# Layer-0 attention: pairing the two heads' probability transposes into one DMA per query block, with the ring, its waits and the value-matmul lag resized to match

A Trainium2 kernel in raw Bass, reviewed for correctness before it was run.

## The reference

~~~python
import numpy as np
import jax
import jax.numpy as jnp
def _softmax(x, axis=-1):
    return jax.nn.softmax(x, axis=axis)
def _gelu(x):
    return jax.nn.gelu(x, approximate=True)
def _silu(x):
    return jax.nn.silu(x)
def _sigmoid(x):
    return jax.nn.sigmoid(x)
def _layernorm(x, axis=-1, eps=1e-05):
    m = jnp.mean(x, axis=axis, keepdims=True)
    v = jnp.var(x, axis=axis, keepdims=True)
    return (x - m) / jnp.sqrt(v + eps)
def _scatter_add(tgt, idx, src, axis=0):
    return tgt.at[idx].add(src)
def _segment_sum(src, seg, n):
    return jax.ops.segment_sum(src, seg, n)
kernel_name = 'mk_sandwich_d2_jaxref_r8_08216d'
def setup_inputs(seed: int=0):
    np.random.seed(seed)
    _w = jnp.asarray
    def _L0_attn_setup():
        import jax, jax.numpy as jnp
        import numpy as np
        B, S, D = (2, 256, 256)
        H = 16
        HD = D // H
        key = jax.random.key(seed)
        k1, k2, k3, k4, k5 = jax.random.split(key, 5)
        x = jax.random.normal(k1, (B, S, D), dtype=jnp.bfloat16)
        W_qkv = (jax.random.normal(k2, (D, 3 * D), dtype=jnp.float32) * (1.0 / np.sqrt(D))).astype(jnp.bfloat16)
        b_qkv = (jax.random.normal(k3, (3 * D,), dtype=jnp.float32) * 0.02).astype(jnp.bfloat16)
        W_out = (jax.random.normal(k4, (D, D), dtype=jnp.float32) * (1.0 / np.sqrt(D))).astype(jnp.bfloat16)
        b_out = (jax.random.normal(k5, (D,), dtype=jnp.float32) * 0.02).astype(jnp.bfloat16)
        return {'x': x, 'W_qkv': W_qkv, 'b_qkv': b_qkv, 'W_out': W_out, 'b_out': b_out}
    _L0_attn_in = _L0_attn_setup()
    def _L0_ffn_setup():
        import jax, jax.numpy as jnp
        import numpy as np
        TOP_K = 4
        NUM_EXPERTS = 16
        key = jax.random.key(seed)
        ks = jax.random.split(key, 6)
        B, S, H, I, E = (2, 128, 256, 224, NUM_EXPERTS)
        return {'x': jax.random.normal(ks[0], (B, S, H), dtype=jnp.float32), 'router_w': jax.random.normal(ks[1], (E, H), dtype=jnp.float32) * 0.02, 'expert_bias': jnp.zeros((E,), dtype=jnp.float32), 'gate_proj': jax.random.normal(ks[2], (E, H, I), dtype=jnp.float32) * 0.02, 'up_proj': jax.random.normal(ks[3], (E, H, I), dtype=jnp.float32) * 0.02, 'down_proj': jax.random.normal(ks[4], (E, I, H), dtype=jnp.float32) * 0.02}
    _L0_ffn_in = _L0_ffn_setup()
    def _L1_attn_setup():
        import jax, jax.numpy as jnp
        import numpy as np
        B, S, D = (2, 256, 256)
        H = 32
        HD = D // H
        def _forgetting_attn(x, Wq, Wk, Wv, Wf, bf, Wo):
            b, s, _ = x.shape
            q = (x @ Wq.T).reshape(b, s, H, HD)
            k = (x @ Wk.T).reshape(b, s, H, HD)
            v = (x @ Wv.T).reshape(b, s, H, HD)
            f = jax.nn.log_sigmoid((x @ Wf.T + bf).astype(jnp.float32))
            c = jnp.cumsum(f, axis=1)
            scale = 1.0 / np.sqrt(HD)
            scores = jnp.einsum('bihd,bjhd->bhij', q, k) * scale
            scores = scores + (c[:, :, None, :] - c[:, None, :, :]).transpose(0, 3, 1, 2)
            causal = jnp.tril(jnp.ones((s, s), dtype=bool))
            scores = jnp.where(causal[None, None], scores, -jnp.inf)
            p = jax.nn.softmax(scores, axis=-1)
            o = jnp.einsum('bhij,bjhd->bihd', p, v).reshape(b, s, D)
            return o @ Wo.T
        key = jax.random.key(seed)
        ks = jax.random.split(key, 7)
        s = 1.0 / np.sqrt(D)
        return {'hidden_states': jax.random.normal(ks[0], (B, S, D), dtype=jnp.float32), 'Wq': jax.random.normal(ks[1], (D, D), dtype=jnp.float32) * s, 'Wk': jax.random.normal(ks[2], (D, D), dtype=jnp.float32) * s, 'Wv': jax.random.normal(ks[3], (D, D), dtype=jnp.float32) * s, 'Wf': jax.random.normal(ks[4], (H, D), dtype=jnp.float32) * s, 'bf': jax.random.normal(ks[5], (H,), dtype=jnp.float32) * 0.1, 'Wo': jax.random.normal(ks[6], (D, D), dtype=jnp.float32) * s}
    _L1_attn_in = _L1_attn_setup()
    def _L1_ffn_setup():
        import jax, jax.numpy as jnp
        import numpy as np
        HIDDEN = 256
        INTER = 1024
        B, S = (4, 128)
        def _qmatmul(x, w_int8, scale):
            y = jnp.einsum('bsh,ho->bso', x, w_int8.astype(x.dtype))
            return y * scale
        key = jax.random.key(seed)
        ks = jax.random.split(key, 7)
        x = jax.random.normal(ks[0], (B, S, HIDDEN), dtype=jnp.float32)
        w_gate = jax.random.randint(ks[1], (HIDDEN, INTER), -128, 128, dtype=jnp.int32).astype(jnp.int8)
        w_up = jax.random.randint(ks[2], (HIDDEN, INTER), -128, 128, dtype=jnp.int32).astype(jnp.int8)
        w_down = jax.random.randint(ks[3], (INTER, HIDDEN), -128, 128, dtype=jnp.int32).astype(jnp.int8)
        s_gate = jax.random.uniform(ks[4], (INTER,), dtype=jnp.float32) * 0.02 + 0.001
        s_up = jax.random.uniform(ks[5], (INTER,), dtype=jnp.float32) * 0.02 + 0.001
        s_down = jax.random.uniform(ks[6], (HIDDEN,), dtype=jnp.float32) * 0.02 + 0.001
        return {'x': x, 'w_gate': w_gate, 'w_up': w_up, 'w_down': w_down, 's_gate': s_gate, 's_up': s_up, 's_down': s_down}
    _L1_ffn_in = _L1_ffn_setup()
    _d = {'L0_attn_x': _L0_attn_in['x'], 'L0_attn_W_qkv': _L0_attn_in['W_qkv'], 'L0_attn_b_qkv': _L0_attn_in['b_qkv'], 'L0_attn_W_out': _L0_attn_in['W_out'], 'L0_attn_b_out': _L0_attn_in['b_out'], 'L0_ffn_router_w': _L0_ffn_in['router_w'], 'L0_ffn_expert_bias': _L0_ffn_in['expert_bias'], 'L0_ffn_gate_proj': _L0_ffn_in['gate_proj'], 'L0_ffn_up_proj': _L0_ffn_in['up_proj'], 'L0_ffn_down_proj': _L0_ffn_in['down_proj'], 'L1_attn_Wq': _L1_attn_in['Wq'], 'L1_attn_Wk': _L1_attn_in['Wk'], 'L1_attn_Wv': _L1_attn_in['Wv'], 'L1_attn_Wf': _L1_attn_in['Wf'], 'L1_attn_bf': _L1_attn_in['bf'], 'L1_attn_Wo': _L1_attn_in['Wo'], 'L1_ffn_w_gate': _L1_ffn_in['w_gate'], 'L1_ffn_w_up': _L1_ffn_in['w_up'], 'L1_ffn_w_down': _L1_ffn_in['w_down'], 'L1_ffn_s_gate': _L1_ffn_in['s_gate'], 'L1_ffn_s_up': _L1_ffn_in['s_up'], 'L1_ffn_s_down': _L1_ffn_in['s_down']}
    _x0 = _d['L0_attn_x']
    _d['L0_attn_x'] = jax.random.normal(jax.random.fold_in(jax.random.key(seed), 1), (2, 1024, 256), dtype=_x0.dtype)
    del _x0
    return _d
def reference(L0_attn_x, L0_attn_W_qkv, L0_attn_b_qkv, L0_attn_W_out, L0_attn_b_out, L0_ffn_router_w, L0_ffn_expert_bias, L0_ffn_gate_proj, L0_ffn_up_proj, L0_ffn_down_proj, L1_attn_Wq, L1_attn_Wk, L1_attn_Wv, L1_attn_Wf, L1_attn_bf, L1_attn_Wo, L1_ffn_w_gate, L1_ffn_w_up, L1_ffn_w_down, L1_ffn_s_gate, L1_ffn_s_up, L1_ffn_s_down):
    def _L0_attn_ref(x, W_qkv, b_qkv, W_out, b_out):
        import jax, jax.numpy as jnp
        import numpy as np
        B, S, D = (2, 256, 256)
        H = 16
        HD = D // H
        n_batch, n_tokens, _ = x.shape
        qkv = x @ W_qkv + b_qkv
        q, k, v = jnp.split(qkv, 3, axis=-1)
        q_h = q.reshape(n_batch, n_tokens, H, HD).transpose(0, 2, 1, 3)
        k_h = k.reshape(n_batch, n_tokens, H, HD).transpose(0, 2, 1, 3)
        v_h = v.reshape(n_batch, n_tokens, H, HD).transpose(0, 2, 1, 3)
        scale = jnp.asarray(np.sqrt(HD), dtype=x.dtype)
        coef = jnp.einsum('bhqd,bhkd->bhqk', q_h, k_h) / scale
        causal = jnp.tril(jnp.ones((n_tokens, n_tokens), dtype=bool))
        coef = jnp.where(causal[None, None], coef, jnp.asarray(-jnp.inf, dtype=coef.dtype))
        attn = jax.nn.softmax(coef, axis=-1)
        att_h = jnp.einsum('bhqk,bhkd->bhqd', attn, v_h)
        att = att_h.transpose(0, 2, 1, 3).reshape(n_batch, n_tokens, D)
        return att @ W_out + b_out
    def _L0_ffn_ref(x, router_w, expert_bias, gate_proj, up_proj, down_proj):
        import jax, jax.numpy as jnp
        import numpy as np
        TOP_K = 4
        NUM_EXPERTS = 16
        logits = jnp.einsum('bsh,eh->bse', x, router_w) + expert_bias
        scores = jax.nn.softmax(logits, axis=-1)
        top_w, top_idx = jax.lax.top_k(scores, TOP_K)
        top_w = top_w / jnp.sum(top_w, axis=-1, keepdims=True)
        g = jnp.einsum('bsh,khe->bske', x, gate_proj)
        u = jnp.einsum('bsh,khe->bske', x, up_proj)
        act = jax.nn.silu(g) * u
        out = jnp.einsum('bske,keh->bskh', act, down_proj)
        sel = jnp.take_along_axis(out, top_idx[..., None], axis=2)
        return jnp.sum(sel * top_w[..., None], axis=2)
    def _L1_attn_ref(hidden_states, Wq, Wk, Wv, Wf, bf, Wo):
        import jax, jax.numpy as jnp
        import numpy as np
        B, S, D = (2, 256, 256)
        H = 32
        HD = D // H
        def _forgetting_attn(x, Wq, Wk, Wv, Wf, bf, Wo):
            b, s, _ = x.shape
            q = (x @ Wq.T).reshape(b, s, H, HD)
            k = (x @ Wk.T).reshape(b, s, H, HD)
            v = (x @ Wv.T).reshape(b, s, H, HD)
            f = jax.nn.log_sigmoid((x @ Wf.T + bf).astype(jnp.float32))
            c = jnp.cumsum(f, axis=1)
            scale = 1.0 / np.sqrt(HD)
            scores = jnp.einsum('bihd,bjhd->bhij', q, k) * scale
            scores = scores + (c[:, :, None, :] - c[:, None, :, :]).transpose(0, 3, 1, 2)
            causal = jnp.tril(jnp.ones((s, s), dtype=bool))
            scores = jnp.where(causal[None, None], scores, -jnp.inf)
            p = jax.nn.softmax(scores, axis=-1)
            o = jnp.einsum('bhij,bjhd->bihd', p, v).reshape(b, s, D)
            return o @ Wo.T
        return _forgetting_attn(hidden_states, Wq, Wk, Wv, Wf, bf, Wo)
    def _L1_ffn_ref(x, w_gate, w_up, w_down, s_gate, s_up, s_down):
        import jax, jax.numpy as jnp
        import numpy as np
        HIDDEN = 256
        INTER = 1024
        B, S = (4, 128)
        def _qmatmul(x, w_int8, scale):
            y = jnp.einsum('bsh,ho->bso', x, w_int8.astype(x.dtype))
            return y * scale
        gate = jax.nn.silu(_qmatmul(x, w_gate, s_gate))
        up = _qmatmul(x, w_up, s_up)
        fuse = gate * up
        return _qmatmul(fuse, w_down, s_down)
    x = L0_attn_x
    x = x + _layernorm(_L0_attn_ref(_layernorm(x, axis=-1), L0_attn_W_qkv, L0_attn_b_qkv, L0_attn_W_out, L0_attn_b_out), axis=-1)
    x = x + _layernorm(_L0_ffn_ref(_layernorm(x, axis=-1), L0_ffn_router_w, L0_ffn_expert_bias, L0_ffn_gate_proj, L0_ffn_up_proj, L0_ffn_down_proj), axis=-1)
    x = x + _layernorm(_L1_attn_ref(_layernorm(x, axis=-1), L1_attn_Wq, L1_attn_Wk, L1_attn_Wv, L1_attn_Wf, L1_attn_bf, L1_attn_Wo), axis=-1)
    x = x + _layernorm(_L1_ffn_ref(_layernorm(x, axis=-1), L1_ffn_w_gate, L1_ffn_w_up, L1_ffn_w_down, L1_ffn_s_gate, L1_ffn_s_up, L1_ffn_s_down), axis=-1)
    return x
_drawn_inputs = setup_inputs
def setup_inputs(seed=0):
    import zlib
    import numpy as np
    out = dict(_drawn_inputs(seed))
    spreads = {'L0_ffn_expert_bias': (0.0, 0.1)}
    factors = {'L1_attn_bf': 2.934}
    for name, (base, spread) in spreads.items():
        noise = np.random.default_rng([zlib.crc32(name.encode()), seed]).standard_normal(out[name].shape)
        drawn = base * np.exp(spread * noise) if base else spread * noise
        out[name] = jnp.asarray(drawn.astype(out[name].dtype))
    for name, factor in factors.items():
        out[name] = (out[name] * factor).astype(out[name].dtype)
    return out
~~~

## The kernel before

This version passed the check below.

Parts that the change does not touch are left out, as marked.

~~~python
from contextlib import ExitStack
import concourse.bass as bass
from concourse import mybir
ALU = mybir.AluOpType
ACT = mybir.ActivationFunctionType
F32 = mybir.dt.float32
BF16 = mybir.dt.bfloat16
I8 = mybir.dt.int8
I32 = mybir.dt.int32
P = 128
B = 2
S = 1024
D = 256
T = B * S // P
TB = S // P
KC = D // P
EPS = 1e-5
E = 16
TOPK = 4
I0 = 224
IC = I0 // 2
I1 = 1024
FC = I1 // P
GT = 4
NG = T // GT
H1 = 32
MASKED = -1e30
TILES = 79
HI = 80
RIDE = 8
OUT = 4
CHOICES = TOPK * T
PER = 8
U32 = mybir.dt.uint32
class Core:
# ... lines 36 to 42 left out
    def sb(self, name, shape, dt):
        return self.ctx.enter_context(self.nc.sbuf_tensor(f"{self.tag}_{name}", shape, dt))
    def ps(self, name, shape, dt):
        return self.ctx.enter_context(self.nc.psum_tensor(f"{self.tag}_{name}", shape, dt))
    def sem(self, name):
        s = Core.semaphores.enter_context(self.nc.semaphore(f"{self.tag}_{name}_{Core.age}"))
# ... lines 49 to 144 left out
def normalise(nc, tag, x, xT=None, ident=None, dt=None, res=None):
    with ExitStack() as ctx:
# ... lines 147 to 151 left out
        if xT is not None:
            per = 4 if dt == BF16 else 2
            second = Norm(nc, Core(nc, ctx, tag + "n"), dt == BF16)
            xn = c.sb("xn", [P, T, D], dt)
            turned = c.ps("turned", [P, 2, KC, per, P], dt)
            turn_done, copied = (c.sem(n) for n in ("turn_done", "copied"))
        block = ctx.enter_context(nc.Block())
# ... lines 159 to 165 left out
        def _(dve):
            if res is not None:
# ... lines 168 to 172 left out
                for t in range(T + 1):
                    if t < T:
                        if first.rounded:
                            first.tile(dve, t, y[:, t, :], yn[:, t, :])
# ... lines 177 to 185 left out
                for t in range(T):
                    second.count(t, x)
            if xT is not None:
                second.scales(dve)
                for t in range(T):
                    second.tile(dve, t, x[:, t, :], xn[:, t, :])
        if xT is not None:
            @block.tensor
            def _(pe):
                for g in range(T // per):
                    pe.wait_ge(second.normed, per * (g + 1))
                    if g >= 2:
                        pe.wait_ge(copied, g - 1)
                    for k in range(KC):
                        for i in range(per):
                            last = nc.tensor.transpose(turned[:, g % 2, k, i, :],
                                                       xn[:, per * g + i, k * P:(k + 1) * P], ident[:])
                    last.then_inc(turn_done, 1)
        @block.scalar
        def _(act):
            if res is not None and not first.rounded:
                for t in range(T):
                    first.tile_on_act(act, t, y[:, t, :], yn[:, t, :])
            if xT is not None:
                for g in range(T // per):
                    act.wait_ge(turn_done, g + 1)
                    nc.scalar.copy(xT[:, :, g * per * P:(g + 1) * per * P],
                                   turned[:, g % 2].rearrange("p k i n -> p k (i n)")).then_inc(copied, 1)
                act.wait_ge(copied, T // per)
def qkv0(nc, xT, w, b, bv, q_rows, k_rows, v_units):
    hd, heads = 16, 16
    with ExitStack() as ctx:
        c = Core(nc, ctx, "qkv0")
        w_sb = c.sb("w", [P, KC, 3 * D], BF16)
        b_sb = c.sb("b", [P, 2 * KC], BF16)
        bq = c.sb("bq", [P, 2 * KC], F32)
        bv_sb = c.sb("bv", [P, D], BF16)
        qk = c.sb("qk", [P, 2 * KC, B * S], BF16)
        raw = c.sb("raw", [P, 4, 512], BF16)
        vraw = c.sb("vraw", [P, 2, D], BF16)
        acc = c.ps("acc", [P, 4, 512], F32)
        vacc = c.ps("vacc", [P, 2, 512], F32)
        names = ("loaded", "bias_ready", "acc_ready", "raw_ready", "qk_ready", "v_acc", "vraw_ready", "v_ready", "stored")
        loaded, bias_ready, acc_ready, raw_ready, qk_ready, v_acc, vraw_ready, v_ready, stored = (c.sem(n) for n in names)
        block = ctx.enter_context(nc.Block())
        @block.sync
        def _(sp):
            sp.dma_start(w_sb[:], w.rearrange("(k p) n -> p k n", p=P)).then_inc(loaded, 16)
            sp.dma_start(b_sb[:], b[0:2 * D].rearrange("(c p) -> p c", p=P), allow_slow_non_contiguous=True).then_inc(loaded, 16)
            sp.dma_start(bv_sb[:], bv[0:1, :].broadcast_to([P, D])).then_inc(loaded, 16)
            for ch in range(2 * KC):
                rows = (q_rows if ch < KC else k_rows)
                for s in range(B):
                    sp.wait_ge(qk_ready, 4 * ch + 2 * s + 2)
                    sp.dma_start(rows[s * D + (ch % KC) * P:s * D + (ch % KC + 1) * P, :],
                                 qk[:, ch, s * S:(s + 1) * S]).then_inc(stored, 16)
            sp.wait_ge(stored, 16 * 2 * KC * B)
        @block.tensor
        def _(pe):
            pe.wait_ge(loaded, 48)
            for ch in range(2 * KC):
                for n in range(4):
                    i = 4 * ch + n
                    if i >= 4:
                        pe.wait_ge(raw_ready, i - 3)
                    for k in range(KC):
                        last = nc.tensor.matmul(acc[:, i % 4, :], w_sb[:, k, ch * P:(ch + 1) * P],
                                                xT[:, k, n * 512:(n + 1) * 512], start=(k == 0), stop=(k == KC - 1))
                    last.then_inc(acc_ready, 1)
            for t in range(T):
                if t >= 2:
                    pe.wait_ge(vraw_ready, t - 1)
                for k in range(KC):
                    last = nc.tensor.matmul(vacc[:, t % 2, 0:D], xT[:, k, t * P:(t + 1) * P],
                                            w_sb[:, k, 2 * D:3 * D], start=(k == 0), stop=(k == KC - 1))
                last.then_inc(v_acc, 1)
        @block.scalar
        def _(act):
            for i in range(8 * KC):
                act.wait_ge(acc_ready, i + 1)
                if i >= 4:
                    act.wait_ge(qk_ready, i - 3)
                nc.scalar.mul(raw[:, i % 4, :], acc[:, i % 4, :], 0.25 if i // 4 < KC else 1.0).then_inc(raw_ready, 1)
            for t in range(T):
                act.wait_ge(v_acc, t + 1)
                if t >= 2:
                    act.wait_ge(v_ready, t - 1)
                nc.scalar.copy(vraw[:, t % 2, :], vacc[:, t % 2, 0:D]).then_inc(vraw_ready, 1)
        @block.vector
        def _(dve):
            dve.wait_ge(loaded, 48)
            nc.vector.tensor_scalar(bq[:, 0:KC], b_sb[:, 0:KC], 0.25, None, ALU.mult).then_inc(bias_ready, 1)
            nc.vector.tensor_copy(bq[:, KC:2 * KC], b_sb[:, KC:2 * KC]).then_inc(bias_ready, 1)
            dve.wait_ge(bias_ready, 2)
            for i in range(8 * KC):
                ch = i // 4
                dve.wait_ge(raw_ready, i + 1)
                nc.vector.tensor_scalar(qk[:, ch, (i % 4) * 512:(i % 4 + 1) * 512], raw[:, i % 4, :], bq[:, ch:ch + 1],
                                        None, ALU.add).then_inc(qk_ready, 1)
            for t in range(T):
                dve.wait_ge(vraw_ready, t + 1)
                u0 = (t // TB) * (heads // 2)
                nc.vector.tensor_tensor(
                    out=v_units[:, u0:u0 + heads // 2, t % TB, :],
                    in0=vraw[:, t % 2, :].rearrange("p (u d) -> p u d", d=2 * hd),
                    in1=bv_sb[:, :].rearrange("p (u d) -> p u d", d=2 * hd), op=ALU.add).then_inc(v_ready, 1)
            dve.wait_ge(v_ready, T)
RING = 4
HW = 32
SLOTS = 3
SIDE = S // 2
ORDER = (1, 2, 5, 6, 7, 4, 3, 0)
POS = tuple(ORDER.index(qb) for qb in range(TB))
def columns_of(kb):
    at = [POS[qb] for qb in range(kb, TB)]
    return min(at) * P, (max(at) + 1) * P
FIRST_HEAD = (1, 3, 5, 6, 10, 11, 14, 15, 18, 19, 22, 23)
def row_chunks():
    own = []
    for qb in (0, 7, 1, 6, 2, 5, 3, 4):
        own += [(qb, lo, min(512, (qb + 1) * P - lo)) for lo in range(0, (qb + 1) * P, 512)]
    pieces = [iter(own), iter(own)]
    heads = [0 if i in FIRST_HEAD else 1 for i in range(2 * len(own))]
    return [(qb, h, lo, w) for h in heads for qb, lo, w in (next(pieces[h]),)]
CHUNKS = row_chunks()
NC = len(CHUNKS)
TURN = "turn"
def exp_groups():
    return [(kb, (h,)) for kb in range(TB // 2) for h in range(2)] + [(kb, (0, 1)) for kb in range(TB // 2, TB)]
GROUPS = exp_groups()
NGR = len(GROUPS)
GR = 6
VALUES = {1: (0,), 3: (1,), 5: (2,), 7: (3,), 9: (4, 5), 10: (6, 7)}
LATER = ((12, 13), (14, 15), (16, 17), (18, 19), (20, 21), (22, 23),
         (0, 1), (2, 3), (TURN,), (4, 5, 6), (7, 8, 9), (10, 11))
def row_entries(units):
    out = [(0, c) for c in range(NC // 2)]
    for u in range(-1, units):
        for slot in LATER:
            for what in slot:
                to = u + 1 if what == TURN or what >= NC // 2 else u + 2
                if to < units:
                    out.append((to, what))
    return out
def stairs():
    out = []
    for blk in range(TB):
        edges = (0, 43, 86) if blk < 3 else (0, 64)
        out += [(blk * P + lo, blk * P + hi, (blk + 1) * P) for lo, hi in zip(edges, edges[1:])]
    return out
STAIRS = len(stairs())
def items():
    out, at = [], 0
    for qb in range(TB):
        for h in range(2):
            out.append((qb, h, at))
            at += (qb + 1) * P
    return out, at
ITEMS, COLS = items()
NI = len(ITEMS)
TURNED = 8
LAG = 5
def rounded_attention(nc, units, hd, q_rows, k_rows, v_units, att, mask, ident_b, middle, gate, up, wparts):
    with ExitStack() as ctx:
        c = Core(nc, ctx, "a0")
        q_sb = c.sb("q", [P, 2, S], BF16)
        k_sb = c.sb("k", [P, 2, S], BF16)
        v_sb = c.sb("v", [P, 2, TB, 2 * hd], BF16)
        rows = c.sb("rows", [P, 2, COLS], BF16)
        unread = c.sb("unread", [P, 2, S], BF16)
        turned_sb = c.sb("turned_sb", [P, TURNED, TB, P], BF16)
        mx = c.sb("mx", [P, 2, NI], BF16)
        total = c.sb("total", [P, 2, NI], F32)
        totb = c.sb("totb", [P, 2, NI], BF16)
        inv = c.sb("inv", [P, 2, NI], F32)
        raw = c.sb("raw", [P, 2, KC, 2, I0], F32)
        rest = c.sb("rest", [P, KC, 2 * I0], F32)
        sc = c.ps("sc", [P, 3, 2, 512], F32)
        o = c.ps("o", [P, 2, 512], F32)
        split_done = c.sem("split_done")
        raw_loaded = (c.sem("raw_loaded0"), c.sem("raw_loaded1"))
        names = ("sc_ready", "maxed", "less_max", "exp_done", "summed", "inv_ready", "p_ready", "pv_done", "o_copied", "v_ready")
        (sc_ready, maxed, less_max, exp_done, summed, inv_ready, p_ready, pv_done, o_copied,
         v_ready) = (c.sem(n) for n in names)
        turned = [c.sem(f"turned{i}") for i in range(TURNED)]
        qk_loaded = (c.sem("qk_loaded0"), c.sem("qk_loaded1"))
        mid = middle(Core(nc, ctx, "mid"), sc, o, rows[:, (units - 2) % 2])
        block = ctx.enter_context(nc.Block())
        total_items = units * NI
        @block.sync
        def _(sp):
            def load(u):
                for h in range(2):
                    at = u * (2 * hd) + h * hd
                    sp.dma_start(q_sb[32 * h:32 * h + hd, u % 2], q_rows[at:at + hd, :]).then_inc(qk_loaded[u % 2], 16)
                    sp.dma_start(k_sb[32 * h:32 * h + hd, u % 2], k_rows[at:at + hd, :]).then_inc(qk_loaded[u % 2], 16)
            load(0)
            load(1)
            mid.load(sp)
            for u in range(units):
                if u + 2 < units:
                    sp.wait_ge(sc_ready, NI * (u + 1))
                    load(u + 2)
                for e, (qb, h, at) in enumerate(ITEMS):
                    n = NI * u + e
                    sp.wait_ge(p_ready, n + 1)
                    if n >= TURNED:
                        sp.wait_ge(pv_done, n - TURNED + 1)
                    sp.dma_start_transpose(turned_sb[:, n % TURNED, 0:qb + 1, :],
                                           rows[:, u % 2, at:at + (qb + 1) * P]).then_inc(turned[n % TURNED], 16)
            mid.store(sp)
        @block.tensor
        def _(pe):
            def scores(n):
                u, (qb, h, _) = n // NI, ITEMS[n % NI]
                if n % NI == 0:
                    pe.wait_ge(qk_loaded[u % 2], 64 * (u // 2 + 1))
                if n >= 3:
                    pe.wait_ge(maxed, n - 2)
                for lo in range(0, (qb + 1) * P, 512):
                    w = min(512, (qb + 1) * P - lo)
                    last = nc.tensor.matmul(sc[:, n % 3, lo // 512, 0:w],
                                            q_sb[32 * h:32 * h + hd, u % 2, qb * P:(qb + 1) * P],
                                            k_sb[32 * h:32 * h + hd, u % 2, lo:lo + w], start=True, stop=True)
                last.then_inc(sc_ready, 1)
            def values(n):
                u, (qb, h, _) = n // NI, ITEMS[n % NI]
                if n % NI == 0:
                    pe.wait_ge(v_ready, u + 1)
                    if u >= 2:
                        pe.wait_ge(o_copied, u - 1)
                pe.wait_ge(turned[n % TURNED], 16 * (n // TURNED + 1))
                for kb in range(qb + 1):
                    last = nc.tensor.matmul(o[:, u % 2, (2 * qb + h) * hd:(2 * qb + h + 1) * hd],
                                            turned_sb[:, n % TURNED, kb, :], v_sb[:, u % 2, kb, h * hd:(h + 1) * hd],
                                            start=(kb == 0), stop=(kb == qb))
                last.then_inc(pv_done, 1)
            for n in range(NI):
                scores(n)
            for n in range(total_items + LAG):
                if n + NI < total_items:
                    scores(n + NI)
                if n >= LAG:
                    values(n - LAG)
                if n - LAG == total_items - NI - 1:
                    pe.wait_ge(maxed, total_items)
                    mid.turn_att(pe, 0)
                    mid.turn_att(pe, 1)
                if n - LAG == total_items - NI + 3:
                    mid.project(pe, 0)
                if n - LAG == total_items - NI + 7:
                    mid.project(pe, 1)
            pe.wait_ge(o_copied, units)
            mid.turn_att(pe, 2)
            mid.project(pe, 2)
            mid.turn_att(pe, 3)
            mid.project(pe, 3)
            for g in range(NG):
                mid.turn_x(pe, g)
                mid.route(pe, g)
        @block.scalar
        def _(act):
            def exp(n):
                u, (qb, h, at) = n // NI, ITEMS[n % NI]
                row = rows[:, u % 2, at:at + (qb + 1) * P]
                act.wait_ge(less_max, n + 1)
                nc.scalar.activation(row, row, ACT.Exp).then_inc(exp_done, 1)
            def total_of(n):
                u, e = n // NI, n % NI
                qb, h, at = ITEMS[e]
                w = (qb + 1) * P
                act.wait_ge(exp_done, n + 1)
                if n >= 2:
                    act.wait_ge(summed, n - 1)
                nc.scalar.activation(unread[:, n % 2, 0:w], rows[:, u % 2, at:at + w], ACT.Copy,
                                     accum_out=total[:, u % 2, e:e + 1]).then_inc(summed, 1)
            def finish(u):
                act.wait_ge(pv_done, NI * (u + 1))
                nc.scalar.copy(att[:, :, u * (2 * hd):(u + 1) * (2 * hd)],
                               o[:, u % 2, 0:TB * 2 * hd].rearrange("p (q d) -> p q d", q=TB)).then_inc(o_copied, 1)
            def load_expert(e):
                if e >= 2:
                    act.wait_ge(split_done, 4 * (e - 1))
                for i, w in enumerate((gate, up)):
                    act.dma_start(raw[:, e % 2, :, i, :], w[e].rearrange("(k p) i -> p k i", p=P)).then_inc(raw_loaded[e % 2], 16)
            load_expert(0)
            load_expert(1)
            for n in range(total_items):
                if n % NI == NI - 2 and n // NI + 2 < E:
                    load_expert(n // NI + 2)
                exp(n)
                if n:
                    total_of(n - 1)
                if n % NI == LAG + 1 and n // NI >= 2:
                    finish(n // NI - 2)
            total_of(total_items - 1)
            mid.copy_att(act, 0)
            mid.copy_att(act, 1)
            finish(units - 2)
            mid.copy_raw(act, 0)
            mid.copy_raw(act, 1)
            mid.less_mean_y(act, 0)
            mid.less_mean_y(act, 1)
            mid.less_mean_x(act, 0)
            finish(units - 1)
            mid.copy_att(act, 2)
            mid.copy_raw(act, 2)
            mid.copy_att(act, 3)
            mid.copy_raw(act, 3)
            mid.less_mean_x(act, 1)
            for g in (0, 1):
                mid.scale_x(act, g)
                mid.copy_x(act, g)
            mid.less_mean_y(act, 2)
            mid.less_mean_y(act, 3)
            mid.less_mean_x(act, 2)
            mid.scale_x(act, 2)
            mid.less_mean_x(act, 3)
            mid.copy_x(act, 2)
            mid.scale_x(act, 3)
            mid.copy_x(act, 3)
        @block.gpsimd
        def _(pool):
            def split(e):
                pool.wait_ge(raw_loaded[e % 2], 32 * (e // 2 + 1))
                at = slice(e * KC, (e + 1) * KC)
                def step(i, ins):
                    if i or e:
                        pool.wait_ge(split_done, 4 * e + i)
                    ins().then_inc(split_done, 1)
                split3(nc.gpsimd, raw[:, e % 2].rearrange("p k w i -> p k (w i)"), wparts[:, 0, at], wparts[:, 1, at], wparts[:, 2, at],
                       rest[:], step)
            for u in range(units):
                if u >= 2:
                    pool.wait_ge(pv_done, NI * (u - 1))
                nc.gpsimd.tensor_copy(v_sb[:, u % 2], v_units[:, u]).then_inc(v_ready, 1)
                if u < E:
                    split(u)
            pool.wait_ge(split_done, 4 * E)
            nc.gpsimd.memset(mid.half[:], 0.5).then_inc(mid.half_set, 1)
            pool.wait_ge(mid.half_set, 1)
            for first in (0, 2):
                for of in (mid.of_y, mid.of_x):
                    of.root(pool, first, mid.half)
                    of.root(pool, first + 1, mid.half)
        @block.vector
        def _(dve):
            def maximum(n):
                u, e = n // NI, n % NI
                qb, h, at = ITEMS[e]
                w = (qb + 1) * P
                dve.wait_ge(sc_ready, n + 1)
                if u >= 2:
                    dve.wait_ge(pv_done, n - 2 * NI + 1)
                nc.vector.tensor_tensor_reduce(
                    out=rows[:, u % 2, at:at + w], in0=sc[:, n % 3].rearrange("p a n -> p (a n)")[:, 0:w],
                    in1=mask[:, S - w:S], scale=1.0, scalar=-3e38, op0=ALU.add, op1=ALU.max,
                    accum_out=mx[:, u % 2, e:e + 1]).then_inc(maxed, 1)
            def less(n):
                u, e = n // NI, n % NI
                qb, h, at = ITEMS[e]
                row = rows[:, u % 2, at:at + (qb + 1) * P]
                dve.wait_ge(maxed, n + 1)
                nc.vector.tensor_scalar(row, row, mx[:, u % 2, e:e + 1], None, ALU.subtract).then_inc(less_max, 1)
            def total_rounded(u, first, end):
                dve.wait_ge(summed, NI * u + end)
                nc.vector.tensor_copy(totb[:, u % 2, first:end], total[:, u % 2, first:end]).then_inc(inv_ready, 1)
            def inverse(u, first, end):
                done = 4 * u + (2 if first else 0)
                dve.wait_ge(inv_ready, done + 1)
                nc.vector.reciprocal(inv[:, u % 2, first:end], totb[:, u % 2, first:end]).then_inc(inv_ready, 1)
                dve.wait_ge(inv_ready, done + 2)
            def scale(n):
                u, e = n // NI, n % NI
                qb, h, at = ITEMS[e]
                row = rows[:, u % 2, at:at + (qb + 1) * P]
                nc.vector.tensor_scalar(row, row, inv[:, u % 2, e:e + 1], None, ALU.mult).then_inc(p_ready, 1)
            for n in range(NI):
                maximum(n)
                less(n)
            for u in range(units):
                for e in range(NI):
                    n = NI * u + e
                    ahead = n + NI < total_items
                    if ahead:
                        maximum(n + NI)
                    if e == 0:
                        total_rounded(u, 0, NI // 2)
                    if e == NI // 2 - 2:
                        total_rounded(u, NI // 2, NI)
                    if e:
                        scale(n)
                    if ahead:
                        less(n + NI)
                    if e == 0:
# ... lines 581 to 631 left out
class Middle:
    def __init__(self, nc, c, att, a, x, xT, lg, ident, rows, sc, o, free):
        self.nc, self.att, self.a, self.x, self.xT, self.lg, self.ident = nc, att, a, x, xT, lg, ident
        self.rows = rows
        self.w_sb = c.sb("w", [P, KC, D], BF16)
        self.b_sb = c.sb("b", [P, D], BF16)
# ... lines 638 to 665 left out
    def store(self, sp):
        r = self.rows.rearrange("(t p) d -> p t d", p=P)
        for g in range(NG):
            sp.wait_ge(self.xn_ready, GT * (g + 1))
# ... lines 670 to 784 left out
def split3(engine, src, h, m, l, rest, step):
# ... lines 786 to 788 left out
    step(3, lambda: engine.tensor_tensor(out=l, in0=rest, in1=m, op=ALU.subtract))
def gather_of(rows, source, taken, gathered):
    def gather(pool, i):
        pool.indirect_dma_start(taken[:, i % RIDE, :], None, rows,
                                bass.IndirectOffsetOnAxis(ap=source[:, i:i + 1], axis=0)).then_inc(gathered[i % RIDE], 16)
    return gather
# ... lines 795 to 1103 left out
STORES = {"q": 2, "k": 3}
def tile_at(p):
    return p // TB * TB + ORDER[p % TB]
def natural_pieces(j):
    out = []
    for m, blk in enumerate(range(4 * j, 4 * j + 4)):
        if out and POS[blk] == out[-1][2] + out[-1][1]:
            out[-1][1] += 1
# ... lines 1112 to 1120 left out
def project_and_attend(nc, a, out_rows, chosen, x1, xf, spare, q_rows, k_rows, o_rows, v_units, k_sb, ident, ident_b, mask, load_q, load_k):
# ... lines 1122 to 1125 left out
    entries = row_entries(units)
    entry_of = {e: i for i, e in enumerate(entries)}
    with ExitStack() as ctx:
        c = Core(nc, ctx, "qkv1")
# ... lines 1130 to 1144 left out
        cparts = c.sb("cparts", [B * H1, 3, S], BF16)
        v_sb = c.sb("v_heads", [P, RING, TB, 2, HW], F32)
        mx = c.sb("mx", [P, 2, 2, TB, 2], F32)
        scratch = spare[:].rearrange("p t d -> p (t d)")
# ... lines 1149 to 1159 left out
        facc = upper[0:B * H1, 0:2]
        turned = upper[:, 2:4].rearrange("p h (k i n) -> p h k i n", k=KC, i=2)
        st = lower[:].rearrange("p (a n) m -> p a (n m)", a=2)
        row = upper[:, 0:SLOTS]
# ... lines 1164 to 1171 left out
        turns = ("row_ready", "row_free", "m_parts", "m_clear", "st_ready", "exp_done", "masked",
                 "pv_done", "v_ready", "o_copied", "v_clear")
        (row_ready, row_free, m_parts, m_clear, st_ready, exp_done, masked, pv_done, v_ready, o_copied,
         v_clear) = (c.sem(n) for n in turns)
        out_stored = [c.sem("out_a"), c.sem("out_b")]
        qk_loaded = [c.sem(f"qk_loaded{j}") for j in range(RING)]
        block = ctx.enter_context(nc.Block())
        rows = out_rows[0:TOPK * B * S, :].rearrange("(k t p) d -> t p k d", k=TOPK, p=P)
        q_v = q_rows.rearrange("(a r) n -> r a n", a=8)
        k_v = k_rows.rearrange("(a r) n -> r a n", a=8)
# ... lines 1182 to 1191 left out
        def _(sp):
            def load_made(p):
                if p >= ring:
                    sp.wait_ge(summed, 3 * (p - ring + 1))
                sp.dma_start(made[:, p % ring], rows[tile_at(p)]).then_inc(loaded[p % ring], 16)
            def store(i):
                kind, s, j, ch = todo[i]
# ... lines 1199 to 1207 left out
            for p in range(GT):
                load_made(p)
            for i, w in enumerate((a["wq"], a["wk"], a["wv"])):
                sp.dma_start(w_sb[:, i], w.rearrange("(k p) n -> p k n", p=P)).then_inc(w_loaded, 16)
            sp.dma_start(wf_sb[:], a["wf"].rearrange("(k p) n -> p k n", p=P)).then_inc(w_loaded, 16)
# ... lines 1213 to 1256 left out
        def _(pe):
            def turn(g):
                for h in (2 * g, 2 * g + 1):
# ... lines 1260 to 1262 left out
                    for k in range(KC):
                        for i in range(2):
                            last = nc.tensor.transpose(turned[:, h % 2, k, i, :], xn[:, (2 * h + i) % ring, k * P:(k + 1) * P], ident[:])
                    last.then_inc(x_turned, 1)
            def gate(g):
# ... lines 1268 to 1325 left out
            def turn_max(u):
                n = entry_of[u, TURN]
                pe.wait_ge(m_parts, 3 * (u + 1))
                pe.wait_ge(row_free, n - SLOTS + 1)
                turned = row[:, n % SLOTS].bitcast(BF16)
                for qb in range(TB):
                    last = nc.tensor.transpose(turned[:, POS[qb] * P:(POS[qb] + 1) * P],
                                               mcol[:, u % 2, qb].rearrange("p h r -> p (h r)"), ident_b[:])
                last.then_inc(row_ready, 1)
# ... lines 1335 to 1357 left out
            def values(u, kb):
# ... lines 1359 to 1363 left out
                for side in range(2):
                    for h in range(2):
# ... lines 1366 to 1370 left out
                        last = nc.tensor.matmul(o[at:at + HW, first - SIDE * side:end - SIDE * side],
                                                v_sb[:, u % RING, kb, h, :],
                                                probs[:, (NGR * u + group_of(kb, h)) % GR, to + first:to + end],
                                                start=(kb == 0), stop=(kb >= TB - 2), skip_group_check=True)
                last.then_inc(pv_done, 1)
            pe.wait_ge(gates, 1)
            pe.wait_ge(xT_ready, 2 * NG)
# ... lines 1378 to 1398 left out
            for u in range(units):
                for k in range(NGR):
                    to_u, to_g = (u, k + 2) if k + 2 < NGR else (u + 1, k + 2 - NGR)
                    if to_u < units:
                        scores(to_u, to_g, 0)
                    for m, what in enumerate(LATER[k]):
                        to = u + 1 if what == TURN or what >= NC // 2 else u + 2
                        if to < units:
# ... lines 1407 to 1412 left out
        def _(act):
# ... lines 1414 to 1432 left out
            def copy_x(g):
                for h in (2 * g, 2 * g + 1):
                    act.wait_ge(x_turned, h + 1)
                    nc.scalar.copy(xT[:, :, 2 * h * P:2 * (h + 1) * P], turned[:, h % 2].rearrange("p k i n -> p k (i n)")
                                   ).then_inc(xT_ready, 1)
            def round_high(i):
# ... lines 1439 to 1503 left out
            def copy_out(u):
                act.wait_ge(pv_done, TB * (u + 1))
                if u >= 2:
                    act.wait_ge(out_stored[u % 2], 16 * (u // 2))
                nc.scalar.copy(oT[:, u % 2], o[:]).then_inc(o_copied, 1)
            for u in range(units):
                for g, (kb, heads) in enumerate(GROUPS):
                    n = NGR * u + g
                    lo, hi = columns_of(kb)
                    act.wait_ge(st_ready, n + 1)
                    if n >= GR:
                        gone = GROUPS[(n - GR) % NGR][0]
                        act.wait_ge(pv_done, TB * ((n - GR) // NGR) + gone + 1)
                    if len(heads) == 1:
                        nc.scalar.activation(probs[:, n % GR, lo:hi], st[:, n % 2, lo:hi], ACT.Exp).then_inc(exp_done, 1)
# ... lines 1519 to 1527 left out
        def _(pool):
# ... lines 1529 to 1537 left out
            of_x.root(pool, 1, half)
            nc.gpsimd.memset(v_sb[:], 0.0).then_inc(v_clear, 1)
            of_y.root(pool, 3, half)
            of_x.root(pool, 2, half)
            of_x.root(pool, 3, half)
            pool.wait_ge(set_ones, 2)
            def copy_v(u):
                if u == 0 or u == units // 2:
                    pool.wait_ge(v_out, TB if u == 0 else T)
                if u >= RING:
                    pool.wait_ge(pv_done, TB * (u - RING + 1))
                nc.gpsimd.tensor_copy(v_sb[:, u % RING, :, :, 0:hd + 1], v_units[:, u]).then_inc(v_ready, 1)
            def causal(u, kb):
                n = NGR * u + group_of(kb, 1)
# ... lines 1552 to 1732 left out
def project_and_mlp(nc, o_rows, a, xf, y, ident, out):
    hd = D // H1
    pieces = B * S // 512
    rows = o_rows.rearrange("(b k h s r) n -> b k h s r n", b=B, k=KC, s=2, r=HW)
    with ExitStack() as ctx:
        c = Core(nc, ctx, "last")
# ... lines 1739 to 1756 left out
        inverse, acc = gu, dn[:, 0:2]
        turned = dn[:, 2:4].rearrange("p s (k i n) -> p s k i n", k=KC, n=P)
        names = ("head_loaded", "wo_loaded", "sums_loaded", "inverted", "spread", "divided", "acc_ready", "y1_made", "y1_normed",
                 "x_added", "xn_ready", "x_turned", "high", "middle", "remains", "low", "gu_ready", "th_ready", "gated", "fused",
# ... lines 1761 to 1776 left out
        def load(eng, n, k):
            eng.dma_start(o[:, n, k, :], rows[n // 2, k, :, n % 2, 0:hd, :]).then_inc(loaded[n], 16)
        @block.sync
        def _(sp):
# ... lines 1781 to 1789 left out
        def _(pe):
# ... lines 1791 to 1806 left out
            def turn_x(g):
                for h in (2 * g, 2 * g + 1):
# ... lines 1809 to 1811 left out
                    for k in range(KC):
                        for i in range(2):
                            last = nc.tensor.transpose(turned[:, h % 2, k, i, :], xn[:, 2 * h + i, k * P:(k + 1) * P], ident[:])
                    last.then_inc(x_turned, 1)
            def gate_up(g, ch):
# ... lines 1817 to 1891 left out
        def _(act):
# ... lines 1893 to 1906 left out
            def round_high(g):
                for h in (2 * g, 2 * g + 1):
                    act.wait_ge(x_turned, h + 1)
                    nc.scalar.copy(xs[:, 0, :, pair(h)], turned[:, h % 2].rearrange("p k i n -> p k (i n)")).then_inc(high, 1)
            def round_middle(g):
                act.wait_ge(remains, 2 * (g + 1))
# ... lines 1913 to 1979 left out
        def _(dve):
# ... lines 1981 to 2001 left out
            def less_high(g):
                if g >= 2:
                    dve.wait_ge(low, g - 1)
                for h in (2 * g, 2 * g + 1):
                    dve.wait_ge(high, h + 1)
                    nc.vector.tensor_tensor(out=rest_of(h), in0=turned[:, h % 2].rearrange("p k i n -> p k (i n)"),
                                            in1=xs[:, 0, :, pair(h)], op=ALU.subtract).then_inc(remains, 1)
            def less_middle(g):
# ... lines 2010 to 2116 left out
def forget_attention(nc, a, x1, xf, y, out_rows, chosen, q_rows, k_rows, ident_f, ident_b, mask):
# ... lines 2118 to 2120 left out
    with ExitStack() as ctx:
# ... lines 2122 to 2124 left out
        o_rows = nc.dram_tensor("o1_rows", (units * 4 * HW, SIDE), F32, kind="Internal").ap()
# ... lines 2126 to 2140 left out
def program(nc, a, out):
    with ExitStack() as ctx:
# ... lines 2143 to 2147 left out
        q0_rows = nc.dram_tensor("q0_rows", (B * D, S), BF16, kind="Internal").ap()
        k0_rows = nc.dram_tensor("k0_rows", (B * D, S), BF16, kind="Internal").ap()
        q1_rows = nc.dram_tensor("q1_rows", (8 * B * D, S), BF16, kind="Internal").ap()
        k1_rows = nc.dram_tensor("k1_rows", (8 * B * D, S), BF16, kind="Internal").ap()
        xn_rows = nc.dram_tensor("xn_rows", (B * S, D), BF16, kind="Internal").ap()
        out_rows = nc.dram_tensor("out_rows", (TOPK * B * S + TILES * P, D), F32, kind="Internal").ap()
# ... lines 2154 to 2197 left out
def kernel(**inputs):
# ... lines 2199 to 2235 left out
    for name, v in arrays.items():
        v = _np.ascontiguousarray(v)
        feed[f"in_{name}"] = v
        aps[name] = nc.dram_tensor(f"in_{name}", v.shape, _mybir.dt.from_np(v.dtype), kind="ExternalInput").ap()
    out = nc.dram_tensor("out_0", (B, S, D), _mybir.dt.float32, kind="ExternalOutput").ap()
# ... lines 2241 to 2244 left out
~~~

## The change

The rows of both heads for one query block lie next to each other in `rows`, so one `dma_start_transpose` can turn them together, halving the number of transposing DMAs and their fixed costs. The ring becomes four slots of `2 * TB` blocks in place of eight slots of `TB`, which is the same SBUF. The tensor engine waits for a slot once, at head 0, and picks head 1's blocks at offset `qb + 1`. `LAG` grows from 5 to 6 so that the value matmuls trail far enough behind for a whole pair to be scaled and turned.

~~~diff
--- before.py
+++ after.py
@@ -342,19 +342,19 @@
             at += (qb + 1) * P
     return out, at
 ITEMS, COLS = items()
 NI = len(ITEMS)
-TURNED = 8
-LAG = 5
+TURNED = 4
+LAG = 6
 def rounded_attention(nc, units, hd, q_rows, k_rows, v_units, att, mask, ident_b, middle, gate, up, wparts):
     with ExitStack() as ctx:
         c = Core(nc, ctx, "a0")
         q_sb = c.sb("q", [P, 2, S], BF16)
         k_sb = c.sb("k", [P, 2, S], BF16)
         v_sb = c.sb("v", [P, 2, TB, 2 * hd], BF16)
         rows = c.sb("rows", [P, 2, COLS], BF16)
         unread = c.sb("unread", [P, 2, S], BF16)
-        turned_sb = c.sb("turned_sb", [P, TURNED, TB, P], BF16)
+        turned_sb = c.sb("turned_sb", [P, TURNED, 2 * TB, P], BF16)
         mx = c.sb("mx", [P, 2, NI], BF16)
         total = c.sb("total", [P, 2, NI], F32)
         totb = c.sb("totb", [P, 2, NI], BF16)
         inv = c.sb("inv", [P, 2, NI], F32)
@@ -385,15 +385,15 @@
             for u in range(units):
                 if u + 2 < units:
                     sp.wait_ge(sc_ready, NI * (u + 1))
                     load(u + 2)
-                for e, (qb, h, at) in enumerate(ITEMS):
-                    n = NI * u + e
-                    sp.wait_ge(p_ready, n + 1)
-                    if n >= TURNED:
-                        sp.wait_ge(pv_done, n - TURNED + 1)
-                    sp.dma_start_transpose(turned_sb[:, n % TURNED, 0:qb + 1, :],
-                                           rows[:, u % 2, at:at + (qb + 1) * P]).then_inc(turned[n % TURNED], 16)
+                for qb in range(TB):
+                    m, at, blocks = TB * u + qb, ITEMS[2 * qb][2], 2 * (qb + 1)
+                    sp.wait_ge(p_ready, 2 * m + 2)
+                    if m >= TURNED:
+                        sp.wait_ge(pv_done, 2 * (m - TURNED) + 2)
+                    sp.dma_start_transpose(turned_sb[:, m % TURNED, 0:blocks, :],
+                                           rows[:, u % 2, at:at + blocks * P]).then_inc(turned[m % TURNED], 16)
             mid.store(sp)
         @block.tensor
         def _(pe):
             def scores(n):
@@ -413,12 +413,14 @@
                 if n % NI == 0:
                     pe.wait_ge(v_ready, u + 1)
                     if u >= 2:
                         pe.wait_ge(o_copied, u - 1)
-                pe.wait_ge(turned[n % TURNED], 16 * (n // TURNED + 1))
+                m = n // 2
+                if h == 0:
+                    pe.wait_ge(turned[m % TURNED], 16 * (m // TURNED + 1))
                 for kb in range(qb + 1):
                     last = nc.tensor.matmul(o[:, u % 2, (2 * qb + h) * hd:(2 * qb + h + 1) * hd],
-                                            turned_sb[:, n % TURNED, kb, :], v_sb[:, u % 2, kb, h * hd:(h + 1) * hd],
+                                            turned_sb[:, m % TURNED, h * (qb + 1) + kb, :], v_sb[:, u % 2, kb, h * hd:(h + 1) * hd],
                                             start=(kb == 0), stop=(kb == qb))
                 last.then_inc(pv_done, 1)
             for n in range(NI):
                 scores(n)
~~~

## The check

The check is the build for the chip, then a run in the instruction-level simulator with its race detector on. The run must end, and the outputs must be finite and agree with the reference within bounds. The ways it can end:

A. it passes
B. a data race: two accesses to the same memory (SBUF, PSUM or DRAM) that nothing orders, a PSUM bank conflict among them
C. a semaphore race: a wait that different increments can meet, or an increment or clear that is not ordered with a wait and can change what the wait sees
D. deadlock or hang: instructions wait on each other for ever, whether the build finds the cycle, the simulator stops, or the run times out
E. NaN or inf turns up in an output or on the way
F. wrong values: finite, but they differ from the reference by more than the check allows
G. a read of memory that was never written or still holds another tile's data, or an access out of bounds
H. the build refuses the kernel: no space, an operand or instruction that the hardware rules do not allow, or a check of the builder such as low-precision accumulation
I. the chip stops the program with an error

## The review, before the run

**Layout and indices.** `items()` emits (qb,0) and then (qb,1), each `(qb + 1) * P` columns wide. `ITEMS[2 * qb][2]` is therefore head 0's start, and head 1 begins exactly `(qb + 1) * P` later. The DMA covers `2 * (qb + 1)` blocks. Head 0 is blocks 0..qb and head 1 is qb+1..2qb+1, which `h * (qb + 1) + kb` reads. The largest case is qb=7, 16 blocks, exactly `2 * TB`. Blocks beyond `blocks` are never read. With n = 16u+2qb+h, `n // 2` is 8u+qb, the same m as SP's `TB * u + qb`.

**SBUF.** The ring was 8·8·128·2 B = 16 KiB per partition and is now 4·16·128·2 B = 16 KiB. Four semaphores replace eight.

**rows, written by DVE and read by the DMA.** `sp.wait_ge(p_ready, 2 * m + 2)` covers both scales of the pair, since `scale` adds one per item in order. The rewrite two units later is `maximum`, which waits `pv_done >= n - 2 * NI + 1`. For head 0 that means values(2m) has finished. That matmul came after PE's wait on the full paired DMA, so the DMA has read both rows.

**turned_sb reuse.** DMA m overwrites slot m%4 after `pv_done >= 2 * (m - TURNED) + 2`, so both heads' matmuls of pair m−4 are complete.

**turned semaphores.** Each slot gains 16 per use, and PE waits `16 * (m // TURNED + 1)`. DMA m+4 cannot issue until PE has passed the wait for m, so one DMA at most is in flight per semaphore. Waiting only at h == 0 is enough, because head 1 follows on the same queue. All transposes issue from SP, so there is one crossbar stream.

**Deadlock, steady state.** This is where a lag change can bite.
- DVE step n needs scores(n+16), issued in PE iteration n. PE has by then completed values(n−7).
- For n−7 even, that needs scales n−7 and n−6, both from earlier DVE steps. The old code needed values(n−6), hence scale n−6, so the slack is the same.
- With p_ready near n, SP reaches m' = n/2−1 while PE uses (n−6)/2. That is three live slots of four.
- SP's last transpose of a unit needs `pv_done >= NI*(u+1) - 8`, and PE gets there without that transpose.

**finish and o_copied.** `finish(u-2)` now sits at ACT item 16u+7 and needs pv_done 16(u−1). PE reaches that in iteration 16(u−1)+5. exp(16u+7) already implies that PE issued scores in iteration 16(u−1)+7, so the wait is already met. PE's values(16u), in iteration 16u+6, waits for this copy. ACT needs only DVE step 16(u−1)+7 for it. `total_rounded(u, 0, 8)` needs ACT item 16u+8, just after `finish`, with no cycle.

**Tail.** The `mid` calls follow values at total−NI−1, +3 and +7, all odd items, where a pair closes. Each needs the same highest p_ready as before, so DVE work interleaved in the last unit meets no new dependency. `wait_ge(maxed, total_items)` comes after the last scores and protects `sc`. Reuse of `rows[:, 0]` still follows all of unit 14's values.

**PSUM.** `sc` uses six banks and `o` two; accumulation groups and start/stop are unchanged. Numerics are unchanged.

**Builder rules.** The dtype is 2-byte, there are 128 partitions, and the 256-byte block offsets satisfy the 32-byte alignment that the Trainium skill's "DMA: Bandwidth & Descriptors" page asks for. That page states no width limit that 2048 columns would break.

Least trusted: the `dma_start_transpose` of `[P, 2048]` into 16 blocks. The earlier version never exceeded 1024 columns, and the builder's limits are not visible here.

Chances: A 88%, B 2%, C 1%, D 3%, E 0.5%, F 1.5%, G 0.5%, H 3%, I 0.5%.
Forecast: A.

## The result

The version passed the check. It also gave the right result on a Trainium2 chip.

## Which parts matter

Each of these was run through the same check:

- the change without its part at lines 346 to 347 (from `TURNED = 8`) of the kernel before: was refused by the build ("AssertionError: ran out of SBUF while allocating tensor a0_raw (dt.float32[128, 2, 2, 2, 224]); need 7168B, have 4576B (base=224768, top=229344) /   line 2243, in kernel: program(nc, aps, out) /   line 2178, in program: rounded_attention(nc, units, hd, q0_rows, k0_rows, v_units, att, mask, ident_b, middle, a["gate"], a["up"], wparts)")
- the change without its part at lines 389 to 395 (from `for e, (qb, h, at) in enumerate(ITEMS):`) of the kernel before: read memory that it had not written, or went out of bounds ("RuntimeError: Attempt to read data for sbuf tensor a0_turned_sb (id: 40) accessed memory that's uninitialized")
- the change without its part at lines 417 to 420 (from `pe.wait_ge(turned[n % TURNED], 16 * (n // TURNED + 1))`) of the kernel before: deadlocked ("DeadlockException: Deadlock detected! / simulate(): machine quiescent with 54 timeline(s) still parked — deadlock: /   core 0 I-1129: parked on DeviceAcquire { device: Engine { engine: PE, component: WAIT_STAGE }, role: OTHER, parts: DeviceParts { mask: 65535, mode: 0 } }")

## Why

**Head offsets and the ring.** `items()` puts head 1's row `(qb + 1) * P` columns after head 0's, so one transpose of `blocks` = `2 * (qb + 1)` puts head 1 at block `qb + 1`. PE reads exactly that with `h * (qb + 1) + kb`. The widest case, qb = 7, fills 16 = `2 * TB` blocks. An offset of `TB` instead would read blocks nobody wrote for every qb below 7 in the first unit (not run).

The producer-side run supports this. With the old per-item DMAs kept and four slots, DMA 0 fills slot 0 block 0 and DMA 1 fills slot 1 block 0. `values(1)` then has no wait of its own and reads slot 0 block 1. The first DMA to write that block is DMA 4, and nothing orders DMA 4 before that read. The run stopped on an uninitialised read of `a0_turned_sb`. The message does not name the instruction, but the count fits.

**Space.** Four slots of 16 blocks take 4·16·128·2 = 16384 B per partition, as eight slots of 8 did. Leaving `TURNED` at 8 makes it 32768 B. That run was refused at `a0_raw`: 7168 B needed, 4576 B left. Eight slots of the doubled width do not fit; halving the slot count keeps the bytes as they were.

**Reuse in both directions.** `sp.wait_ge(p_ready, 2 * m + 2)` covers both scales before the DMA reads `rows`. `sp.wait_ge(pv_done, 2 * (m - TURNED) + 2)` covers both heads' matmuls before a slot is overwritten. One less in the first count would leave head 1's scale unordered. One less in the second would leave head 1's matmul unordered in the last unit; in earlier units `scale(2m+1)` already follows `maximum(2m+17)`, whose scores PE issues after that matmul (not run).

Rewriting `rows` two units later waits `pv_done >= n - 2 * NI + 1`. For head 0 that means `values(2m)` has finished. It suffices because `values(2m)` itself waited for the whole paired DMA, which had read head 1's row too.

**PE's waits.** Slot `m % TURNED` gains 16 per use, and PE asks `16 * (m // TURNED + 1)`. The wait at `h == 0` serves head 1 because both run in order on one queue.

The run with the old consumer shows the cost of indexing by n.
- In PE's code order, `values(6)` (loop trip 12) stands before `scores(29)` (trip 13).
- `values(6)` would wait for `turned[2]` to reach 32, which only DMA 6 supplies.
- SP holds DMA 6 until `p_ready` is 14, that is, until DVE's `scale(13)`.
- In DVE order `maximum(29)` stands before `scale(13)`, and it waits for `scores(29)`.

So PE waits for a value that depends on its own later instruction. The run deadlocked. Its dump names PE's wait stage but no loop trip, so the trip comes from the code alone.

**Why the new lag has no such cycle.** An even `values(n)` sits in trip n+6 and needs `scale(n+1)`, which follows `maximum(n+17)`. That needs `scores(n+17)`, issued back in trip n+1. The need runs ahead by a constant one item instead of growing with n.

`finish(u-2)` moves with `LAG` to ACT item 16u+7. It needs `pv_done` = 16(u−1), reached in trip 16(u−1)+5. That is before the scores of trip 16(u−1)+7 which `exp(16u+7)` already required.

**Not settled.** The left-out run on lines 346 to 347 reverted `TURNED` and `LAG` together and failed on space, so no run isolates `LAG`. By the count above, 5 would also be free of this cycle (not run). Part of DVE's loop and the `Middle` bodies are left out of the listing, and only the pass covers them. No timing is shown, so the benefit of fewer transposes is unmeasured here.

## On a chip

The Trainium skill's "DMA: Bandwidth & Descriptors" page says that two transposing streams in flight can silently corrupt each other on the chip. In the printed code every `dma_start_transpose` here is issued from `sp`, one stream, but whether left-out lines transpose elsewhere cannot be told from it. The version did give the right result on a Trainium2 chip, and no repeat count is shown.

## The review in hindsight

The forecast of A was right. Two steps decided it. The first tied SP's `TB * u + qb` to PE's `n // 2` and head 1's start to block `qb + 1`; the runs with one side left out both failed, by the counts above where the two sides no longer agreed. The second was the recurrence "DVE step n needs scores(n+16), issued in PE iteration n", which turns the lag question into a comparison of loop trips and shows a constant look-ahead of one item.

The point about `rows` was also well placed: head 0's reuse wait covers head 1's half of the DMA only through PE's wait on the paired transfer.

The least trusted place, a `[P, 2048]` transpose, was a fair choice, since nothing printed gave the builder's limit. The build accepted it and the chip result was right. No real flaw stands out in the argument.

## What to carry to other kernels

When several transfers are merged into one, re-index the producer, the consumer's wait and the consumer's offset together: here either side left on the old index failed, once as an unwritten read and once as a deadlock. For the deadlock question, write down which loop trip issues what a wait needs; a look-ahead that is constant can be safe, while one that grows with the index can end in a cycle. Recompute the ring's bytes with slot count and slot width together, since doubling the width alone ran out of SBUF.
